# A change to a kernel

A Trainium2 kernel in raw Bass. Each change is traced through the code before it is run; then its result is given, and at the end why.

## The inputs

The reference program's inputs, by name, type and shape:

~~~text
x: float32 [512, 512]
src: int32 [8192]
dst: int32 [8192]
edge_attr_8: float32 [8192, 8]
L0_gnn_Wq: float32 [512, 512]
L0_gnn_bq: float32 [512]
L0_gnn_Wk: float32 [512, 512]
L0_gnn_bk: float32 [512]
L0_gnn_Wv: float32 [512, 512]
L0_gnn_bv: float32 [512]
L0_gnn_Wo: float32 [512, 512]
L0_gnn_bo: float32 [512]
L0_gnn_ln1_g: float32 [512]
L0_gnn_ln1_b: float32 [512]
L0_gnn_ln2_g: float32 [512]
L0_gnn_ln2_b: float32 [512]
L0_gnn_W1: float32 [512, 1024]
L0_gnn_b1: float32 [1024]
L0_gnn_W2: float32 [1024, 512]
L0_gnn_b2: float32 [512]
L1_gnn_W_l: float32 [512, 512]
L1_gnn_b_l: float32 [512]
L1_gnn_W_r: float32 [512, 512]
L1_gnn_gamma: float32 [512]
L1_gnn_beta: float32 [512]
L2_gnn_W1: float32 [512, 1024]
L2_gnn_b1: float32 [1024]
L2_gnn_W2: float32 [1024, 512]
L2_gnn_b2: float32 [512]
L3_gnn_eps: float32 []
L3_gnn_W1: float32 [512, 512]
L3_gnn_b1: float32 [512]
L3_gnn_W2: float32 [512, 512]
L3_gnn_b2: float32 [512]
L3_gnn_gamma: float32 [512]
L3_gnn_beta: float32 [512]
~~~

## The kernel

This version passes the check below. Parts that the changes do not touch are left out, as marked.

~~~python
# ... lines 1 to 3 stand in the diff
ALU = mybir.AluOpType
# ... lines 5 to 10 stand in the diff
U32 = mybir.dt.uint32
P = 128
N = 512
D = 512
F = 1024
H = 8
DH = D // H
E = 8192
NT = N // P
FT = F // P
ET = E // P
BS = 16
NB = N // BS
BT = 3
# ... lines 25 to 34 left out
TINY = 1e-37
COLS = {}
for _name, _tiles in (("bq", NT), ("bk", NT), ("ln1_g", NT), ("ln1_b", NT), ("ln2_g", NT), ("ln2_b", NT),
                      ("b1_0", FT), ("b_l", NT), ("gamma1", NT), ("beta1", NT), ("b1_2", FT), ("b1_3", NT)):
# ... lines 39 to 65 stand in the diff
        idx_src = sb("idx_src", [P, ET], I32)
        idx_dst = sb("idx_dst", [P, ET], I32)
        src_i = sb("src_i", [P, ET], I32)
        src_f = sb("src_f", [P, ET])
# ... lines 70 to 76 left out
        ident = sb("ident", [P, P])
        ident_b = sb("ident_b", [P, P], BF16)
        before = sb("before", [P, P])
        loop_i = sb("loop_i", [P, P])
# ... lines 81 to 95 left out
        gin_c = sb("gin_c", [P, 1])
# ... lines 97 to 102 left out
        dinv_c = sb("dinv_c", [P, NT])
# ... lines 104 to 115 left out
        c2 = wslot[:, 0, :, :]
# ... lines 117 to 120 left out
        rcnt_bc = wpart_f[:, 0:N]
        dinv_bc = wpart_f[:, N:2 * N]
        srec = z_sb[:, :, :].rearrange("p t n -> p (t n)")[:, GT * H:GT * (H + REC)].rearrange(
            "p (g r) -> p g r", r=REC)
        wide_b = wide[:, :, :].rearrange("p a n -> p (a n)").bitcast(BF16)
        w_ring = wide_b[:, 0:2 * BT * 3 * P].rearrange("p (s k c) -> p s k c", s=2 * BT, k=3)
        d_ring = wide_b[:, 2 * BT * 3 * P:2 * BT * (3 * P + N)].rearrange("p (s n) -> p s n", s=2 * BT)
        no_edge = wide_b[:, 0:NT * N].rearrange("p (t n) -> p t n", t=NT)
# ... lines 129 to 142 stand in the diff
        def rowp(name):
            return row_bc[:, ROWS.index(name), :]
        bank = [ctx.enter_context(nc.psum_tensor(f"bank{i}", [P, 512], F32)) for i in range(8)]
# ... lines 146 to 153 stand in the diff
            "rows_made", "tiles_made",
# ... lines 155 to 166 stand in the diff
            sp.wait_ge(S["bias_in"], 16)
            sp.dma_start(x_sb[:, :, :], k_major(x)).then_inc(S["x_in"], 16)
            sp.dma_start(wslot[:, 0, :, :], k_major(wq)).then_inc(S["wq_in"], 16)
            sp.dma_start(wslot[:, 1, :, :], k_major(wk)).then_inc(S["wk_in"], 16)
            sp.dma_start(wslot[:, 2, :, :], k_major(wv)).then_inc(S["wv_in"], 16)
            sp.dma_start(row_bc[:, 0, :], rows[0:1, :].partition_broadcast(P)).then_inc(S["bv_in"], 16)
            sp.wait_ge(S["empties"], 1)
            def clear():
                sp.dma_start(sorted_d[:, :].rearrange("(p s g) r -> p s (g r)", p=P, s=4),
                             empty.unsqueeze(1).broadcast_to([P, 4, GT * REC // 4])).then_inc(S["cleared"], 16)
            clear()
            sp.wait_ge(S["cleared"], 16)
            sp.sem_inc(S["table_ready"], 1)
            sp.dma_start(wslot[:, 3, :, :], k_major(wo)).then_inc(S["wo_in"], 16)
            sp.wait_ge(S["turned"], NT)
            sp.wait_ge(S["earlier_ready"], 1)
            rounds = sp.value_load(rounds_i[0:1, 0:1], min_val=1, max_val=E // CAP + 1)
            with nc.sync.Fori(0, rounds) as r:
                sp.wait_ge(S["round_built"], r + 1)
                sp.wait_ge(S["scattered"], 16 * ET * r + 16 * ET)
                sp.dma_start(srec.rearrange("p g r -> p (g r)"),
                             sorted_d[:, :].rearrange("(p g) r -> p (g r)", p=P)).then_inc(S["srec_in"], 16)
                sp.wait_ge(S["srec_in"], 16 * r + 16)
                clear()
                sp.wait_ge(S["cleared"], 16 * r + 32)
                sp.sem_inc(S["table_ready"], 1)
            sp.wait_ge(S["round_built"], rounds + 1)
            sp.wait_ge(S["b_ready"], rounds * NB + 2)
            for n in range(1, len(ROWS)):
# ... lines 196 to 211 stand in the diff
            sp.wait_ge(S["out_done"], 16 * NT)
        @block.gpsimd
        def _(pool):
            nc.gpsimd.memset(empty, -1.0).then_inc(S["empties"], 1)
            nc.gpsimd.iota(iota_i[:, :], [[1, N]], base=0, channel_multiplier=0).then_inc(S["pool_order"], 1)
            nc.gpsimd.memset(keep, 1.0).then_inc(S["kept"], 1)
            nc.gpsimd.memset(ident[:, :], 0.0).then_inc(S["pool_order"], 1)
            nc.gpsimd.memset(ones[:, :], 1.0).then_inc(S["pool_order"], 1)
            pool.wait_ge(S["pool_order"], 3)
            nc.gpsimd.affine_select(out=ident[:, :], in_=ident[:, :], compare_op=ALU.not_equal, fill=1.0,
                                    base=0, pattern=[[-1, P]], channel_multiplier=1).then_inc(S["consts"], 1)
            nc.gpsimd.affine_select(out=before[:, :], in_=ones[:, :], compare_op=ALU.is_gt, fill=0.0,
                                    base=0, pattern=[[1, P]], channel_multiplier=-1).then_inc(S["consts"], 1)
# ... lines 225 to 232 left out
            with nc.gpsimd.Fori(0, rounds) as r:
# ... lines 234 to 242 left out
                pool.sem_inc(S["rest_steps"], 1)
                def split(n, ins):
                    ins.then_inc(S["rest_steps"], 1)
                    pool.wait_ge(S["rest_steps"], r * 7 + 2 * n)
                    pool.sem_inc(S["rest_steps"], 1)
# ... lines 248 to 251 left out
                nc.gpsimd.tensor_tensor(wpart[:, f, 2, :], wrest[:, f, :], wpart[:, f, 1, :], ALU.subtract
                                        ).then_inc(S["rest_split"], 1)
                with nc.gpsimd.Fori(0, NB // 2) as i:
                    for u in range(2):
                        pool.wait_ge(S["b_out"], r * NB + i * 2 + (u + 3))
                        part = stage[:, u, :]
                        at = bass.ds(i * (2 * BS) + u * BS, BS)
                        nc.gpsimd.tensor_tensor(c2[:, :, at], c2[:, :, at],
                                                part[:, NT * P:].rearrange("p (t i) -> p t i", i=BS), ALU.add)
                        nc.gpsimd.tensor_tensor(big[:, :, at], big[:, :, at],
                                                part[:, 0:NT * P].rearrange("p (a i) -> p a i", i=BS), ALU.add
                                                ).then_inc(S["b_ready"], 1)
            pool.wait_ge(S["b_ready"], rounds * NB + 2)
            for h in range(H):
                for t in range(NT if h < H - 1 else NT // 2):
# ... lines 267 to 288 stand in the diff
            act.dma_start(idx_dst[:, :], dst.rearrange("(p t) -> p t", p=P)).then_inc(S["dst_in"], 16)
            act.dma_start(att_b[:, :, :], bias.rearrange("(p t) h -> p t h", p=P)).then_inc(S["bias_in"], 16)
            act.dma_start(col[:, :], cols).then_inc(S["cols_in"], 16)
            act.dma_start(gin_c[:, :], eps.rearrange("(a b) -> a b", a=1).partition_broadcast(P)
                          ).then_inc(S["eps_in"], 16)
            def ln_std(n, t):
                act.wait_ge(S["ln_var"], n * NT + t + 1)
                nc.scalar.activation(std[:, t:t + 1], mv[:, t, 1:2], ACT.Sqrt, bias=eps_c[:, 0:1]
                                     ).then_inc(S["ln_std"], 1)
            def ln_relu(n, to, done):
                for t in range(NT):
                    ln_std(n, t)
# ... lines 301 to 313 stand in the diff
            nc.scalar.activation(rec[:, :, 2:REC], att_b[:, :, :], ACT.Exp).then_inc(S["weights_exp"], 1)
            act.wait_ge(S["eps_column"], 1)
            ln_relu(0, h_sb, "h_ready")
            for t in range(NT):
                ln_std(1, t)
# ... lines 319 to 325 stand in the diff
                nc.scalar.activation(q_t[:, t, :], bank[4 + t][:, :], ACT.Identity, bias=bq8[:, t:t + 1],
                                     scale=DH ** -0.5).then_inc(S["q_ready"], 1)
            for t in range(NT):
                act.wait_ge(S["k_mm"], t + 1)
                nc.scalar.activation(k_t[:, t, :], bank[t][:, :], ACT.Identity, bias=colp("bk", t)
# ... lines 331 to 335 left out
            with nc.scalar.Fori(0, rounds) as r:
                with nc.scalar.Fori(0, NB // 2) as i:
                    for u in range(2):
# ... lines 339 to 341 left out
                        nc.scalar.copy(stage[:, u, 0:NT * P], bank[4 + u][:, :]).then_inc(S["b_out"], 1)
            def exps(h):
                for t in range(NT):
                    act.wait_ge(S["lowered"], h * NT + t + 1)
                    nc.scalar.activation(score[h % 3][:, t, :], score[h % 3][:, t, :], ACT.Exp
                                         ).then_inc(S["e_ready"], 1)
            for h in range(H):
                for t in range(NT):
                    act.wait_ge(S["st_mm"], h * NT + t + 1)
                    if h >= 3:
                        act.wait_ge(S["p_ready"], (h - 3) * NT + t + 1)
                    if h == 0:
                        act.wait_ge(S["b_ready"], rounds * NB + 2)
                    nc.scalar.copy(score[h % 3][:, t, :], bank[t][:, :]).then_inc(S["score_ready"], 1)
                if h == 0:
                    for t in range(NT):
                        act.wait_ge(S["c2_turned"], t + 1)
                        nc.scalar.copy(c1[:, t, :], bank[4 + t][:, :]).then_inc(S["c1_ready"], 1)
                if h >= 2:
                    exps(h - 2)
            exps(H - 2)
            exps(H - 1)
# ... lines 364 to 379 stand in the diff
                                     ).then_inc(S["lin1_ready"], 1)
                act.wait_ge(S["bn_var"], t + 1)
                nc.scalar.activation(std[:, t:t + 1], mv[:, t, 1:2], ACT.Sqrt, bias=eps_c[:, 0:1]
                                     ).then_inc(S["bn_std"], 1)
                act.wait_ge(S["bn_coef"], t + 1)
# ... lines 385 to 393 stand in the diff
                nc.scalar.activation(z_sb[:, t, :], bank[4 + t][:, :], ACT.Identity, scale=dinv_c[:, t:t + 1]
                                     ).then_inc(S["gcn2_ready"], 1)
# ... lines 396 to 405 stand in the diff
        @block.vector
        def _(dve):
            order = [0]
            def link(ins):
                order[0] += 1
                ins.then_inc(S["vector_order"], 1)
                dve.wait_ge(S["vector_order"], order[0])
            def mark(ins):
                order[0] += 1
# ... lines 415 to 420 stand in the diff
            def ln_coef(n, t, divided=False):
                c = slice(t, t + 1)
                dve.wait_ge(S["ln_std"], n * NT + t + 1)
                link(nc.vector.reciprocal(rstd[:, c], std[:, c]))
                if divided:
                    link(nc.vector.tensor_tensor(rstd[:, c], rstd[:, c], dinv_c[:, c], ALU.mult))
                nc.vector.scalar_tensor_tensor(out=shift[:, c], in0=mv[:, t, 0:1], scalar=-1.0, in1=rstd[:, c],
                                               op0=ALU.mult, op1=ALU.mult).then_inc(S["ln_coef"], 1)
            def ln_plain(n, t, source):
                dve.wait_ge(S["ln_coef"], n * NT + t + 1)
                nc.vector.tensor_scalar(z_sb[:, t, :], source[:, t, :], rstd[:, t:t + 1], shift[:, t:t + 1],
                                        ALU.mult, ALU.add).then_inc(S["z_ready"], 1)
# ... lines 433 to 474 left out
            def make_rows(base):
                at = [0]
# ... lines 477 to 510 left out
            half = NT * H // 2
# ... lines 512 to 565 left out
            nc.vector.tensor_reduce(deg[:, :], c2, AX.X, ALU.add).then_inc(S["deg_ready"], 1)
# ... lines 567 to 602 left out
            for n in range(H + 3):
# ... lines 604 to 609 left out
                if n == H + 1:
                    for t in range(NT // 2, NT):
                        dve.wait_ge(S["e_ready"], (H - 1) * NT + t + 1)
                        p = big[:, t * H + H - 1, :]
                        nc.vector.tensor_tensor(p, score[(H - 1) % 3][:, t, :], p, ALU.mult
                                                ).then_inc(S["last_p_ready"], 1)
                if n == H + 2:
                    dve.wait_ge(S["deg_mm"], 1)
                    nc.vector.tensor_copy(dinv_bc[:, :], bank[0][:, :]).then_inc(S["deg_ready"], 1)
# ... lines 619 to 624 left out
            settle()
            for t in range(NT):
                dve.wait_ge(S["wo_mm"], t + 1)
                link(nc.vector.tensor_tensor(h_sb[:, t, :], bank[4 + t][:, :], h_sb[:, t, :], ALU.add))
                moments(t, h_sb, "ln_var")
# ... lines 630 to 658 stand in the diff
                moments(t, z_sb, "bn_var")
                dve.wait_ge(S["bn_std"], t + 1)
                link(nc.vector.reciprocal(rstd[:, c], std[:, c]))
                link(nc.vector.tensor_tensor(rstd[:, c], rstd[:, c], colp("gamma1", t), ALU.mult))
                link(nc.vector.scalar_tensor_tensor(out=shift[:, c], in0=mv[:, t, 0:1], scalar=-1.0,
# ... lines 664 to 692 stand in the diff
                link(nc.vector.tensor_tensor(h_sb[:, t, :], bank[4 + t][:, :], rowp("b2_3"), ALU.add))
                moments(t, h_sb, "ln_var")
                dve.wait_ge(S["ln_var"], 6 * NT + t + 1)
                mark(nc.vector.scalar_tensor_tensor(out=z_sb[:, t, :], in0=h_sb[:, t, :], scalar=mv[:, t, 0:1],
                                                    in1=rowp("gamma3"), op0=ALU.subtract, op1=ALU.mult))
# ... lines 698 to 703 left out
        def _(pe):
            def tile(ap, t):
                return ap[:, t * P:(t + 1) * P]
            def turn(source, first, done):
                for c in range(NT):
                    for t in range(NT):
                        last = nc.tensor.transpose(tile(bank[first + c], t), tile(source[:, t, :], c), ident[:, :])
                    last.then_inc(S[done], 1)
            def turn_by_row(source, first, ready, base, done):
                for t in range(NT):
                    pe.wait_ge(S[ready], base + t + 1)
                    for c in range(NT):
# ... lines 716 to 729 stand in the diff
                        if ready and m == 0:
                            pe.wait_ge(S[ready], base + k + 1)
                        last = nc.tensor.matmul(bank[b][:, :], tile(a, m), r, start=(k == 0),
                                                stop=(k == len(lhs) - 1))
                    last.then_inc(S[done], 1)
            def ks(a, n=NT):
                return [a[:, k, :] for k in range(n)]
            lo, hi = (0, 1, 2, 3), (4, 5, 6, 7)
# ... lines 738 to 744 left out
            pe.wait_ge(S["wq_in"], 16)
            pe.wait_ge(S["earlier_ready"], 1)
            product(hi, ks(wslot[:, 0, :, :]), ks(t_sb), "q_mm", "t_ready")
            pe.wait_ge(S["wk_in"], 16)
            product(lo, ks(wslot[:, 1, :, :]), ks(t_sb), "k_mm")
            pe.wait_ge(S["wv_in"], 16)
# ... lines 751 to 755 left out
            with nc.tensor.Fori(0, rounds) as r:
                with nc.tensor.Fori(0, NB // 2) as i:
                    for u in range(2):
                        pe.wait_ge(S["b_out"], r * NB + i * 2 + (u + 1))
                        for q in range(BT):
                            slot = u * BT + q
                            pe.wait_ge(S["wd_ready"], r * GT + i * (2 * BT) + (slot + 1))
                            for j in range(NT):
                                to = tile(d_ring[:, slot, :], j)
# ... lines 765 to 768 left out
                                last = nc.tensor.matmul(bank[6 + u][:, j * BS:(j + 1) * BS], to, own_hot[:, bass.ds(i * (2 * BT) + slot, 1), :],
# ... lines 770 to 786 left out
            def peaks_turned(h):
# ... lines 788 to 792 left out
                for t in range(NT):
                    last = nc.tensor.transpose(tile(bank[4], t), tile(peak[:, 2 * (h % 2), :], t), ident[:, :])
# ... lines 795 to 801 left out
            def weighted(h):
# ... lines 803 to 807 left out
                for m in range(NT):
                    o = bank[6 + h % 2][:, m * (DH + 1):(m + 1) * (DH + 1)]
                    for t in range(NT):
                        last = nc.tensor.matmul(o, tile(big[:, t * H + h, :], m), v_sb[:, t, h, :],
                                                start=(t == 0), stop=(t == NT - 1))
                last.then_inc(S["pv_mm"], 1)
            for n in range(H + 3):
# ... lines 815 to 822 left out
                if n == H + 1:
                    pe.wait_ge(S["score_ready"], H * NT)
                    for k in range(NT):
                        last = nc.tensor.matmul(bank[0][:, :], ones[:, :], c1[:, k, :], start=(k == 0),
                                                stop=(k == NT - 1))
                    last.then_inc(S["deg_mm"], 1)
            pe.wait_ge(S["deg_ready"], 2)
            pe.wait_ge(S["att_ready"], H)
            turn(z_sb, 0, "turned")
# ... lines 832 to 848 stand in the diff
                    last = nc.tensor.transpose(tile(bank[4 + c], t), tile(bn_t[:, t, :], c), ident[:, :])
# ... lines 850 to 873 stand in the diff
    from concourse.bass_utils import run_bass_kernel_spmd
    def as_cols(*vectors):
        return np.ascontiguousarray(np.concatenate([np.asarray(v).reshape(-1, P) for v in vectors]).T)
# ... lines 877 to 901 left out
~~~

## The check

Each version is built for the chip and then run in the instruction-level simulator with its race detector on. The run must end, and the outputs must be finite and agree with the reference within bounds. A version can fail by a data race, a semaphore race, a deadlock, NaN or inf, wrong values, a read of memory that it has not written, or a refusal by the build. The simulator fills memory that was never written with NaN and refuses most reads of bytes that still belong to an earlier tile.

## Change 1, to the kernel above

~~~diff
--- before.py
+++ after.py
@@ -1,3 +1,4 @@
+from collections import namedtuple
 from contextlib import ExitStack
 import concourse.bass as bass
 from concourse import mybir
@@ -5,6 +6,7 @@
 ACT = mybir.ActivationFunctionType
 AX = mybir.AxisListType
 F32 = mybir.dt.float32
+F32R = mybir.dt.float32r
 BF16 = mybir.dt.bfloat16
 F16 = mybir.dt.float16
 I32 = mybir.dt.int32
@@ -39,27 +41,32 @@
     COLS[_name] = (sum(t for _, t in COLS.values()), _tiles)
 N_COLS = sum(t for _, t in COLS.values())
 ROWS = ("bv", "bo", "b2_0", "b2_2", "b2_3", "gamma3", "beta3")
+Place = namedtuple("Place", ("full", "rounded"))
 def gnn_kernel(nc, x, src, dst, bias, eps, cols, rows, wq, wk, wv, wo, w1_0, w2_0,
                wl_t, wr_t, w1_2, w2_2, w1_3t, w2_3t, out):
     ctx = ExitStack()
     with ctx:
         def sb(name, shape, dt=F32):
             return ctx.enter_context(nc.sbuf_tensor(name, shape, dt))
+        def sb_rounded(name, shape):
+            at = nc.sbuf_base
+            assert at % 32 == 0
+            return sb(name, shape), nc.alloc_sbuf_tensor_at(name + "_rounded", shape, F32R, offset=at)
         def sem(name):
             return ctx.enter_context(nc.semaphore(name))
         def k_major(w):
             return w.rearrange("(k p) n -> p k n", p=P)
         x_sb = sb("x_sb", [P, NT, D])
-        h_sb = sb("h_sb", [P, NT, D])
-        z_sb = sb("z_sb", [P, NT, D])
-        t_sb = sb("t_sb", [P, NT, N])
-        q_t = sb("q_t", [P, NT, N])
-        k_t = sb("k_t", [P, NT, N])
-        v_sb = sb("v_sb", [P, NT, H, DH + 1])
+        h_sb, h_sb_r = sb_rounded("h_sb", [P, NT, D])
+        z_sb, z_sb_r = sb_rounded("z_sb", [P, NT, D])
+        t_sb, t_sb_r = sb_rounded("t_sb", [P, NT, N])
+        q_t, q_t_r = sb_rounded("q_t", [P, NT, N])
+        k_t, k_t_r = sb_rounded("k_t", [P, NT, N])
+        v_sb, v_sb_r = sb_rounded("v_sb", [P, NT, H, DH + 1])
         c1 = sb("c1", [P, NT, N])
-        wide = sb("wide", [P, FT, N])
-        big = sb("big", [P, NT * H, N])
-        wslot = sb("wslot", [P, 4, NT, D])
+        wide, wide_r = sb_rounded("wide", [P, FT, N])
+        big, big_r = sb_rounded("big", [P, NT * H, N])
+        wslot, wslot_r = sb_rounded("wslot", [P, 4, NT, D])
         row_bc = sb("row_bc", [P, len(ROWS), D])
         col = sb("col", [P, N_COLS])
         bq8 = sb("bq8", [P, NT])
@@ -129,14 +136,24 @@
         peak = wide[:, 2:6, :]
         diag = wide[:, 6:8, :].rearrange("p s (t c) -> p s t c", t=NT)
         score = [t_sb, wslot[:, 1, :, :], wslot[:, 2, :, :]]
-        w1_0s = big[:, 0:8, :].rearrange("p (k a) n -> p k (a n)", a=2)
-        w2_0s = big[:, 8:16, :]
-        wl_s, wr_s = big[:, 16:20, :], big[:, 20:24, :]
-        w1_3s, w2_3s = big[:, 24:28, :], big[:, 28:32, :]
         bn_t = wide[:, NT:, :]
-        w1_2s = wslot[:, 0:2, :, :].rearrange("p s (k a) n -> p (s k) (a n)", a=2)
-        w2_2s = wslot[:, 2:4, :, :].rearrange("p s k n -> p (s k) n")
-        c1_loop, c2_loop = q_t, k_t
+        def both(view, full, rounded):
+            return Place(view(full), view(rounded))
+        h_at = both(lambda a: a[:, :, :], h_sb, h_sb_r)
+        z_at = both(lambda a: a[:, :, :], z_sb, z_sb_r)
+        t_at = both(lambda a: a[:, :, :], t_sb, t_sb_r)
+        spare_at = both(lambda a: a[:, :, :, :].rearrange("p t h d -> p (t h d)")[:, 0:NT * D].rearrange(
+            "p (t n) -> p t n", t=NT), v_sb, v_sb_r)
+        t_lo = both(lambda a: a[:, 3, :, :], wslot, wslot_r)
+        wide_at = both(lambda a: a[:, :, :], wide, wide_r)
+        wide_lo = both(lambda a: a[:, 1:3, :, :].rearrange("p s t n -> p (s t) n"), wslot, wslot_r)
+        c1_hi, c1_lo = both(lambda a: a[:, :, :], q_t, q_t_r), both(lambda a: a[:, :, :], k_t, k_t_r)
+        c2_hi = both(lambda a: a[:, NT:, :], wide, wide_r)
+        c2_lo = both(lambda a: a[:, 0, :, :], wslot, wslot_r)
+        def unit(n):
+            return both(lambda a: a[:, n * FT:(n + 1) * FT, :], big, big_r)
+        weights = {"w1_0": (unit(0), unit(1)), "w2_0": (unit(2), unit(3)), "w_lr": (unit(0), unit(1)),
+                   "w1_2": (unit(2), unit(3)), "w2_2": (unit(0), unit(1)), "w_3": (unit(2), unit(3))}
         def colp(name, t):
             a, _ = COLS[name]
             return col[:, a + t:a + t + 1]
@@ -146,8 +163,11 @@
         sorted_d = nc.dram_tensor("sorted_records", [GT * P, REC], F32)
         S = {name: sem(name) for name in (
             "x_in", "src_in", "dst_in", "bias_in", "cols_in", "rows_in", "eps_in",
-            "wq_in", "wk_in", "wv_in", "wo_in", "w1_0_in", "w2_0_in", "wl_in", "wr_in",
-            "w1_2_in", "w2_2_in", "w1_3_in", "w2_3_in", "srec_in", "cleared", "scattered", "out_done",
+            "wq_in", "wk_in", "wv_in", "wo_in",
+            "w1_0_in", "w1_0_hi", "w1_0_lo", "w2_0_in", "w2_0_hi", "w2_0_lo", "w_lr_in", "w_lr_hi", "w_lr_lo",
+            "w1_2_in", "w1_2_hi", "w1_2_lo", "w2_2_in", "w2_2_hi", "w2_2_lo", "w_3_in", "w_3_hi", "w_3_lo",
+            "hi_ready", "lo_ready", "mean_lo", "base_ready", "rcnt_ready", "dinv_ready", "mean_c1_ready",
+            "gcn_c1_ready", "c2_hi_ready", "mean_ready", "srec_in", "cleared", "scattered", "out_done",
             "vector_order", "scalar_order", "pool_order",
             "consts", "kept", "eps_column", "bias_col", "empties", "ln_var", "ln_std", "ln_coef", "h_ready", "z_ready",
             "edge_sums", "edge_bases", "bias_top", "bias_top_all", "bias_low", "rec_ready", "weights_exp",
@@ -155,12 +175,18 @@
             "turned", "t_ready", "q_mm", "q_ready", "k_mm", "k_ready", "v_mm", "v_ready",
             "c1_ready", "no_edge_ready", "bv_in", "earlier_ready", "index_steps", "split_steps", "round_built", "table_ready", "scatter_open", "b_out", "row_moved",
             "peak_steps", "peaks", "peak_mm", "diag_steps", "diag_ready", "floor_mm", "lowered", "wd_ready", "wd_used", "b_mm", "b_ready",
-            "st_mm", "score_ready", "e_ready", "p_ready", "last_p_ready", "rest_steps", "rest_split", "pv_mm", "att_ready", "bigfree", "wslotfree",
+            "st_mm", "score_ready", "e_ready", "p_ready", "last_p_ready", "rest_steps", "rest_split", "pv_mm", "att_ready",
             "wo_mm", "x1h_ready", "ff1_mm", "ff1_ready", "ff2_mm",
-            "deg_mm", "deg_std", "deg_ready", "c1i_ready", "loop_steps", "c2_turned", "c2_ready", "h_base",
+            "deg_mm", "deg_std", "deg_ready", "loop_steps", "c2_turned", "c2_ready", "h_base",
             "agg1_mm", "agg1_ready", "lin1_mm", "lin1_ready", "bn_var", "bn_std", "bn_coef", "bn_ready",
             "back_mm", "y_ready", "agg2_mm", "agg2_ready", "gcn1_mm", "gcn1_ready", "gcn2_mm", "gcn2_ready",
             "agg2b_mm", "agg3_mm", "agg3_ready", "gin1_mm", "gin1_ready", "gin2_mm", "out_ready")}
+        parts_at = {}
+        for name, tiles in (("ff_in", NT), ("ff_mid", FT), ("h1", NT), ("mean", NT), ("h1_t", NT), ("y", NT),
+                            ("gcn_in", NT), ("gcn_mid", FT), ("gcn_out", NT), ("h3", NT), ("gin_in", NT),
+                            ("gin_mid", NT)):
+            parts_at[name] = parts_at.get("end", 0)
+            parts_at["end"] = parts_at[name] + tiles
         block = ctx.enter_context(nc.Block())
         @block.sync
         def _(sp):
@@ -196,16 +222,25 @@
                 sp.dma_start(row_bc[:, n, :], rows[n:n + 1, :].partition_broadcast(P)
                              ).then_inc(S["rows_in"], 16)
             sp.wait_ge(S["pv_mm"], H)
-            sp.dma_start(w1_0s, k_major(w1_0)).then_inc(S["w1_0_in"], 16)
-            sp.dma_start(w2_0s, k_major(w2_0)).then_inc(S["w2_0_in"], 16)
-            sp.dma_start(wl_s, k_major(wl_t)).then_inc(S["wl_in"], 16)
-            sp.dma_start(wr_s, k_major(wr_t)).then_inc(S["wr_in"], 16)
-            sp.dma_start(w1_3s, k_major(w1_3t)).then_inc(S["w1_3_in"], 16)
-            sp.dma_start(w2_3s, k_major(w2_3t)).then_inc(S["w2_3_in"], 16)
-            sp.wait_ge(S["c2_ready"], NT)
-            sp.dma_start(w1_2s, k_major(w1_2)).then_inc(S["w1_2_in"], 16)
-            sp.wait_ge(S["wo_mm"], NT)
-            sp.dma_start(w2_2s, k_major(w2_2)).then_inc(S["w2_2_in"], 16)
+            def load(name, matrix, half=None):
+                to = weights[name][0].full
+                if half is not None:
+                    to = to[:, half * NT:(half + 1) * NT, :]
+                elif matrix.shape[1] == F:
+                    to = to.rearrange("p (k a) n -> p k (a n)", a=2)
+                sp.dma_start(to, k_major(matrix)).then_inc(S[name + "_in"], 16)
+            load("w1_0", w1_0)
+            load("w2_0", w2_0)
+            sp.wait_ge(S["ff1_mm"], FT)
+            load("w_lr", wl_t, 0)
+            load("w_lr", wr_t, 1)
+            sp.wait_ge(S["ff2_mm"], NT)
+            load("w1_2", w1_2)
+            sp.wait_ge(S["lin1_mm"], NT)
+            load("w2_2", w2_2)
+            sp.wait_ge(S["gcn1_mm"], FT)
+            load("w_3", w1_3t, 0)
+            load("w_3", w2_3t, 1)
             for t in range(NT):
                 sp.wait_ge(S["out_ready"], t + 1)
                 sp.dma_start(out[t * P:(t + 1) * P, :], z_sb[:, t, :]).then_inc(S["out_done"], 16)
@@ -267,22 +302,60 @@
                     pool.wait_ge(S["e_ready"], h * NT + t + 1)
                     p = big[:, t * H + h, :]
                     nc.gpsimd.tensor_tensor(p, score[h % 3][:, t, :], p, ALU.mult).then_inc(S["p_ready"], 1)
+            order = [0]
+            def link(ins):
+                order[0] += 1
+                ins.then_inc(S["loop_steps"], 1)
+                pool.wait_ge(S["loop_steps"], order[0])
+            def weight_lo(name, loaded=16):
+                lo, hi = weights[name]
+                for q in range(4):
+                    part = slice(q * FT // 4, (q + 1) * FT // 4)
+                    pool.wait_ge(S[name + "_hi"], q + 1)
+                    nc.gpsimd.tensor_tensor(lo.rounded[:, part, :], lo.full[:, part, :], hi.full[:, part, :],
+                                            ALU.subtract).then_inc(S[name + "_lo"], 1)
+            def c1_parts(row, done):
+                for t in range(NT):
+                    link(nc.gpsimd.tensor_tensor(c1_lo.full[:, t, :], c1[:, t, :], row[:, :], ALU.mult))
+                    link(nc.gpsimd.tensor_scalar(c1_hi.rounded[:, t, :], c1_lo.full[:, t, :], 1.0, None, ALU.mult))
+                    nc.gpsimd.tensor_tensor(c1_lo.rounded[:, t, :], c1_lo.full[:, t, :], c1_hi.full[:, t, :],
+                                            ALU.subtract).then_inc(S[done], 1)
             pool.wait_ge(S["eps_in"], 16)
-            nc.gpsimd.tensor_scalar(gin_c[:, :], gin_c[:, :], 1.0, None, ALU.add).then_inc(S["loop_steps"], 1)
+            link(nc.gpsimd.tensor_scalar(gin_c[:, :], gin_c[:, :], 1.0, None, ALU.add))
+            link(nc.gpsimd.tensor_scalar(loop_i[:, :], ident[:, :], gin_c[:, 0:1], None, ALU.mult))
+            pool.wait_ge(S["c1_ready"], NT)
+            for t in range(NT):
+                d = slice(t * P, (t + 1) * P)
+                nc.gpsimd.tensor_tensor(c2[:, t, d], c2[:, t, d], loop_i[:, :], ALU.add
+                                        ).then_inc(S["c2_ready"], 1)
+            weight_lo("w1_0")
+            pool.wait_ge(S["z_ready"], 2 * NT)
+            for t in range(NT):
+                link(nc.gpsimd.tensor_tensor(h_sb[:, t, :], h_sb[:, t, :], rowp("b2_0"), ALU.add))
+                nc.gpsimd.tensor_tensor(h_sb[:, t, :], h_sb[:, t, :], x_sb[:, t, :], ALU.add
+                                        ).then_inc(S["base_ready"], 1)
+            weight_lo("w2_0")
             pool.wait_ge(S["st_mm"], H * NT)
-            pool.wait_ge(S["loop_steps"], 1)
-            nc.gpsimd.tensor_scalar(loop_i[:, :], ident[:, :], gin_c[:, 0:1], None, ALU.mult
-                                    ).then_inc(S["loop_steps"], 1)
-            nc.gpsimd.tensor_copy(c2_loop[:, :, :], c2).then_inc(S["loop_steps"], 1)
-            pool.wait_ge(S["c1_ready"], NT)
-            nc.gpsimd.tensor_copy(c1_loop[:, :, :], c1[:, :, :]).then_inc(S["loop_steps"], 1)
-            pool.wait_ge(S["loop_steps"], 4)
+            pool.wait_ge(S["rcnt_ready"], 1)
+            c1_parts(rcnt_bc, "mean_c1_ready")
+            weight_lo("w_lr")
+            for t in range(NT):
+                pool.wait_ge(S["hi_ready"], parts_at["mean"] + t + 1)
+                nc.gpsimd.tensor_tensor(wide_lo.rounded[:, t, :], wide_lo.full[:, t, :], wide[:, t, :],
+                                        ALU.subtract).then_inc(S["mean_lo"], 1)
+            pool.wait_ge(S["agg1_mm"], NT)
             for t in range(NT):
                 d = slice(t * P, (t + 1) * P)
-                nc.gpsimd.tensor_tensor(c2_loop[:, t, d], c2_loop[:, t, d], loop_i[:, :], ALU.add
+                link(nc.gpsimd.tensor_tensor(c1[:, t, d], c1[:, t, d], ident[:, :], ALU.add))
+            pool.wait_ge(S["dinv_ready"], 2)
+            c1_parts(dinv_bc, "gcn_c1_ready")
+            weight_lo("w1_2")
+            weight_lo("w2_2")
+            weight_lo("w_3")
+            pool.wait_ge(S["c2_hi_ready"], NT)
+            for t in range(NT):
+                nc.gpsimd.tensor_tensor(c2_lo.rounded[:, t, :], c2[:, t, :], c2_hi.full[:, t, :], ALU.subtract
                                         ).then_inc(S["c2_ready"], 1)
-                nc.gpsimd.tensor_tensor(c1_loop[:, t, d], c1_loop[:, t, d], ident[:, :], ALU.add
-                                        ).then_inc(S["c1i_ready"], 1)
         @block.scalar
         def _(act):
             act.dma_start(idx_src[:, :], src.rearrange("(p t) -> p t", p=P)).then_inc(S["src_in"], 16)
@@ -301,13 +374,17 @@
                     act.wait_ge(S["ln_coef"], n * NT + t + 1)
                     nc.scalar.activation(to[:, t, :], x_sb[:, t, :], ACT.Relu, bias=shift[:, t:t + 1],
                                          scale=rstd[:, t:t + 1]).then_inc(S[done], 1)
-            def to_t(done, banks, gain=None, offset=None):
+            def weight_hi(name, q):
+                part = slice(q * FT // 4, (q + 1) * FT // 4)
+                lo, hi = weights[name]
+                nc.scalar.copy(hi.rounded[:, part, :], lo.full[:, part, :]).then_inc(S[name + "_hi"], 1)
+            def to_t(done, banks, to=t_sb, gain=None, offset=None):
                 for t in range(NT):
                     act.wait_ge(S["turned"], done + t + 1)
                     kw = {}
                     if gain:
                         kw = dict(bias=colp(offset, t), scale=colp(gain, t))
-                    nc.scalar.activation(t_sb[:, t, :], bank[banks + t][:, :], ACT.Identity, **kw
+                    nc.scalar.activation(to[:, t, :], bank[banks + t][:, :], ACT.Identity, **kw
                                          ).then_inc(S["t_ready"], 1)
             act.wait_ge(S["bias_low"], 1)
             act.wait_ge(S["empties"], 1)
@@ -319,7 +396,7 @@
             act.wait_ge(S["cols_in"], 16)
             nc.scalar.mul(bq8[:, :], col[:, COLS["bq"][0]:COLS["bq"][0] + NT], DH ** -0.5
                           ).then_inc(S["scalar_order"], 1)
-            to_t(0, 0, "ln1_g", "ln1_b")
+            to_t(0, 0, t_sb, "ln1_g", "ln1_b")
             act.wait_ge(S["scalar_order"], 1)
             for t in range(NT):
                 act.wait_ge(S["q_mm"], t + 1)
@@ -364,16 +441,28 @@
             to_t(NT, 0)
             for t in range(NT):
                 ln_std(2, t)
+                if t == 0:
+                    act.wait_ge(S["w1_0_in"], 16)
+                    weight_hi("w1_0", 0)
+                if t < NT - 1:
+                    weight_hi("w1_0", t + 1)
             nc.scalar.activation(dinv_c[:, :], deg[:, :], ACT.Sqrt, bias=1.0).then_inc(S["deg_std"], 1)
-            to_t(2 * NT, 0, "ln2_g", "ln2_b")
+            to_t(2 * NT, 0, t_lo.full, "ln2_g", "ln2_b")
             act.wait_ge(S["deg_ready"], 3)
             nc.scalar.activation(dinv_bc[:, :], dinv_bc[:, :], ACT.Sqrt, bias=1.0).then_inc(S["deg_std"], 1)
             for f in range(FT):
                 act.wait_ge(S["ff1_mm"], f + 1)
-                nc.scalar.activation(wide[:, f, :], bank[(4 + f) % 8][:, :], ACT.Silu, bias=colp("b1_0", f)
+                nc.scalar.activation(wide_lo.full[:, f, :], bank[(4 + f) % 8][:, :], ACT.Silu, bias=colp("b1_0", f)
                                      ).then_inc(S["ff1_ready"], 1)
+                if f == 0:
+                    act.wait_ge(S["w2_0_in"], 16)
+                if f < 4:
+                    weight_hi("w2_0", f)
             ln_relu(3, h_sb, "h_ready")
-            to_t(3 * NT, 4)
+            for t in range(NT):
+                act.wait_ge(S["agg1_mm"], t + 1)
+                nc.scalar.copy(wide_lo.full[:, t, :], bank[t][:, :]).then_inc(S["mean_ready"], 1)
+            to_t(3 * NT, 4, t_lo.full)
             for t in range(NT):
                 act.wait_ge(S["lin1_mm"], t + 1)
                 nc.scalar.activation(z_sb[:, t, :], bank[t][:, :], ACT.Identity, bias=colp("b_l", t)
@@ -385,9 +474,12 @@
                 nc.scalar.activation(bn_t[:, t, :], z_sb[:, t, :], ACT.Relu, bias=shift[:, t:t + 1],
                                      scale=rstd[:, t:t + 1]).then_inc(S["bn_ready"], 1)
             ln_relu(4, z_sb, "y_ready")
+            for t in range(NT):
+                act.wait_ge(S["agg2_mm"], t + 1)
+                nc.scalar.copy(t_lo.full[:, t, :], bank[t][:, :]).then_inc(S["agg2_ready"], 1)
             for f in range(FT):
                 act.wait_ge(S["gcn1_mm"], f + 1)
-                nc.scalar.activation(wide[:, f, :], bank[(4 + f) % 8][:, :], ACT.Relu, bias=colp("b1_2", f)
+                nc.scalar.activation(wide_lo.full[:, f, :], bank[(4 + f) % 8][:, :], ACT.Relu, bias=colp("b1_2", f)
                                      ).then_inc(S["gcn1_ready"], 1)
             for t in range(NT):
                 act.wait_ge(S["gcn2_mm"], t + 1)
@@ -396,10 +488,10 @@
             ln_relu(5, h_sb, "h_ready")
             for t in range(NT):
                 act.wait_ge(S["agg3_mm"], t + 1)
-                nc.scalar.copy(t_sb[:, t, :], bank[4 + t][:, :]).then_inc(S["agg3_ready"], 1)
+                nc.scalar.copy(z_sb[:, t, :], bank[4 + t][:, :]).then_inc(S["agg3_ready"], 1)
             for t in range(NT):
                 act.wait_ge(S["gin1_mm"], t + 1)
-                nc.scalar.activation(wide[:, t, :], bank[t][:, :], ACT.Relu, bias=colp("b1_3", t)
+                nc.scalar.activation(wide_lo.full[:, t, :], bank[t][:, :], ACT.Relu, bias=colp("b1_3", t)
                                      ).then_inc(S["gin1_ready"], 1)
             for t in range(NT):
                 ln_std(6, t)
@@ -415,6 +507,23 @@
                 ins.then_inc(S["vector_order"], 1)
             def settle():
                 dve.wait_ge(S["vector_order"], order[0])
+            split_tiles = [0]
+            def split_hi(name, t, whole, hi):
+                assert split_tiles[0] == parts_at[name] + t
+                split_tiles[0] += 1
+                nc.vector.tensor_copy(hi.rounded[:, t, :], whole.full[:, t, :]).then_inc(S["hi_ready"], 1)
+            def split_lo(name, t, whole, hi, lo=None):
+                dve.wait_ge(S["hi_ready"], parts_at[name] + t + 1)
+                to = whole if lo is None else lo
+                nc.vector.tensor_tensor(to.rounded[:, t, :], whole.full[:, t, :], hi.full[:, t, :], ALU.subtract
+                                        ).then_inc(S["lo_ready"], 1)
+            def weight_hi(name, loaded=16):
+                lo, hi = weights[name]
+                dve.wait_ge(S[name + "_in"], loaded)
+                for q in range(4):
+                    part = slice(q * FT // 4, (q + 1) * FT // 4)
+                    nc.vector.tensor_copy(hi.rounded[:, part, :], lo.full[:, part, :]
+                                          ).then_inc(S[name + "_hi"], 1)
             def moments(t, source, done):
                 link(nc.vector.bn_stats(stats[:, t, :], source[:, t, :]))
                 nc.vector.bn_aggr(mv[:, t, :], stats[:, t, :]).then_inc(S[done], 1)
@@ -630,29 +739,42 @@
                 ln_coef(2, t)
                 ln_plain(2, t, h_sb)
             for t in range(NT):
-                link(nc.vector.tensor_tensor(h_sb[:, t, :], h_sb[:, t, :], rowp("b2_0"), ALU.add))
-                mark(nc.vector.tensor_tensor(h_sb[:, t, :], h_sb[:, t, :], x_sb[:, t, :], ALU.add))
+                dve.wait_ge(S["t_ready"], 2 * NT + t + 1)
+                split_hi("ff_in", t, t_lo, t_at)
+                split_lo("ff_in", t, t_lo, t_at)
             dve.wait_ge(S["deg_ready"], 2)
             nc.vector.tensor_single_scalar(rcnt_bc[:, :], dinv_bc[:, :], 1.0, ALU.max).then_inc(S["deg_ready"], 1)
             dve.wait_ge(S["deg_ready"], 3)
-            link(nc.vector.reciprocal(rcnt_bc[:, :], rcnt_bc[:, :]))
+            nc.vector.reciprocal(rcnt_bc[:, :], rcnt_bc[:, :]).then_inc(S["rcnt_ready"], 1)
+            for f in range(FT):
+                dve.wait_ge(S["ff1_ready"], f + 1)
+                split_hi("ff_mid", f, wide_lo, wide_at)
+                split_lo("ff_mid", f, wide_lo, wide_at)
             dve.wait_ge(S["deg_std"], 2)
-            mark(nc.vector.reciprocal(dinv_bc[:, :], dinv_bc[:, :]))
-            mark(nc.vector.reciprocal(dinv_c[:, :], dinv_c[:, :]))
-            settle()
-            for t in range(NT):
+            nc.vector.reciprocal(dinv_bc[:, :], dinv_bc[:, :]).then_inc(S["dinv_ready"], 1)
+            nc.vector.reciprocal(dinv_c[:, :], dinv_c[:, :]).then_inc(S["dinv_ready"], 1)
+            for t in range(NT):
+                dve.wait_ge(S["base_ready"], t + 1)
                 dve.wait_ge(S["ff2_mm"], t + 1)
                 link(nc.vector.tensor_tensor(x_sb[:, t, :], bank[4 + t][:, :], h_sb[:, t, :], ALU.add))
                 moments(t, x_sb, "ln_var")
                 ln_coef(3, t)
-            for t in range(NT):
-                dve.wait_ge(S["agg1_mm"], t + 1)
-                nc.vector.tensor_tensor(wide[:, t, :], bank[t][:, :], rcnt_bc[:, :], ALU.mult
-                                        ).then_inc(S["agg1_ready"], 1)
-            dve.wait_ge(S["h_ready"], 2 * NT)
+                dve.wait_ge(S["h_ready"], NT + t + 1)
+                split_hi("h1", t, h_at, z_at)
+                split_lo("h1", t, h_at, z_at, spare_at)
+                if t == NT - 2:
+                    weight_hi("w_lr", 32)
+            for t in range(NT):
+                dve.wait_ge(S["mean_ready"], t + 1)
+                split_hi("mean", t, wide_lo, wide_at)
+            for t in range(NT):
+                dve.wait_ge(S["t_ready"], 3 * NT + t + 1)
+                split_hi("h1_t", t, t_lo, t_at)
+                split_lo("h1_t", t, t_lo, t_at)
             for t in range(NT):
                 mark(nc.vector.tensor_tensor(x_sb[:, t, :], x_sb[:, t, :], h_sb[:, t, :], ALU.add))
             settle()
+            weight_hi("w1_2")
             for t in range(NT):
                 c = slice(t, t + 1)
                 dve.wait_ge(S["lin1_ready"], t + 1)
@@ -664,29 +786,56 @@
                                                     in1=rstd[:, c], op0=ALU.mult, op1=ALU.mult))
                 nc.vector.tensor_tensor(shift[:, c], shift[:, c], colp("beta1", t), ALU.add
                                         ).then_inc(S["bn_coef"], 1)
-            for t in range(NT + 1):
+            for t in range(NT + 2):
                 if t < NT:
                     dve.wait_ge(S["back_mm"], t + 1)
                     link(nc.vector.tensor_tensor(x_sb[:, t, :], bank[4 + t][:, :], x_sb[:, t, :], ALU.add))
                     moments(t, x_sb, "ln_var")
-                if t >= 1:
+                if 1 <= t < NT + 1:
                     ln_coef(4, t - 1, divided=True)
-            for t in range(NT):
-                dve.wait_ge(S["agg2_mm"], t + 1)
-                nc.vector.tensor_tensor(t_sb[:, t, :], bank[t][:, :], dinv_bc[:, :], ALU.mult
-                                        ).then_inc(S["agg2_ready"], 1)
+                if t >= 2:
+                    dve.wait_ge(S["y_ready"], t - 1)
+                    split_hi("y", t - 2, z_at, spare_at)
+                    split_lo("y", t - 2, z_at, spare_at)
+            for t in range(NT):
+                dve.wait_ge(S["agg2_ready"], t + 1)
+                split_hi("gcn_in", t, t_lo, t_at)
+                split_lo("gcn_in", t, t_lo, t_at)
+            weight_hi("w2_2")
+            for f in range(FT):
+                dve.wait_ge(S["gcn1_ready"], f + 1)
+                split_hi("gcn_mid", f, wide_lo, wide_at)
+                split_lo("gcn_mid", f, wide_lo, wide_at)
+            weight_hi("w_3", 32)
+            for t in range(NT):
+                dve.wait_ge(S["gcn2_ready"], t + 1)
+                split_hi("gcn_out", t, z_at, spare_at)
+                split_lo("gcn_out", t, z_at, spare_at)
+            dve.wait_ge(S["c2_ready"], NT)
+            for t in range(NT):
+                nc.vector.tensor_copy(c2_hi.rounded[:, t, :], c2[:, t, :]).then_inc(S["c2_hi_ready"], 1)
             for t in range(NT):
                 dve.wait_ge(S["agg2b_mm"], t + 1)
-                link(nc.vector.scalar_tensor_tensor(out=h_sb[:, t, :], in0=bank[t][:, :], scalar=dinv_c[:, t:t + 1],
-                                                    in1=rowp("b2_2"), op0=ALU.mult, op1=ALU.add))
+                link(nc.vector.tensor_tensor(h_sb[:, t, :], bank[t][:, :], rowp("b2_2"), ALU.add))
                 link(nc.vector.scalar_tensor_tensor(out=x_sb[:, t, :], in0=h_sb[:, t, :], scalar=0.0,
                                                     in1=x_sb[:, t, :], op0=ALU.max, op1=ALU.add))
                 moments(t, x_sb, "ln_var")
                 ln_coef(5, t)
+                dve.wait_ge(S["h_ready"], 2 * NT + t + 1)
+                split_hi("h3", t, h_at, t_at)
+                split_lo("h3", t, h_at, t_at)
             dve.wait_ge(S["h_ready"], 3 * NT)
             for t in range(NT):
                 mark(nc.vector.tensor_tensor(x_sb[:, t, :], x_sb[:, t, :], rowp("beta3"), ALU.add))
             settle()
+            for t in range(NT):
+                dve.wait_ge(S["agg3_ready"], t + 1)
+                split_hi("gin_in", t, z_at, spare_at)
+                split_lo("gin_in", t, z_at, spare_at)
+            for t in range(NT):
+                dve.wait_ge(S["gin1_ready"], t + 1)
+                split_hi("gin_mid", t, wide_lo, wide_at)
+                split_lo("gin_mid", t, wide_lo, wide_at)
             for t in range(NT):
                 c = slice(t, t + 1)
                 dve.wait_ge(S["gin2_mm"], t + 1)
@@ -716,14 +865,43 @@
                         last = nc.tensor.transpose(tile(bank[first + c], t), tile(source[:, t, :], c), ident[:, :])
                         if t == NT - 1:
                             last.then_inc(S[done], 1)
-            def product_by_row(banks, lhs, rhs, ready, base, done):
+            def halves(hi, lo, n=NT):
+                return [(hi.rounded[:, k, :], lo.rounded[:, k, :]) for k in range(n)]
+            def reads(name, n=NT, lo_ready="lo_ready"):
+                at = parts_at[name]
+                return [(at + k + 1, lo_ready, at + k + 1 - (at if lo_ready != "lo_ready" else 0)) for k in range(n)]
+            def product_by_row(banks, lhs, rhs, ready, done):
                 for k, (a, r) in enumerate(zip(lhs, rhs)):
-                    pe.wait_ge(S[ready], base + k + 1)
+                    pe.wait_ge(S["hi_ready"], ready[k][0])
                     for m, b in enumerate(banks):
-                        last = nc.tensor.matmul(bank[b][:, :], tile(a, m), r, start=(k == 0),
+                        nc.tensor.matmul(bank[b][:, :], tile(a[0], m), r[0], start=(k == 0), stop=False)
+                    pe.wait_ge(S[ready[k][1]], ready[k][2])
+                    for m, b in enumerate(banks):
+                        nc.tensor.matmul(bank[b][:, :], tile(a[0], m), r[1], start=False, stop=False)
+                        last = nc.tensor.matmul(bank[b][:, :], tile(a[1], m), r[0], start=False,
                                                 stop=(k == len(lhs) - 1))
                         if k == len(lhs) - 1:
                             last.then_inc(S[done], 1)
+            def product_in_parts(banks, lhs, rhs, ready, done):
+                for m, b in enumerate(banks):
+                    for k, (a, r) in enumerate(zip(lhs, rhs)):
+                        if ready and m == 0:
+                            pe.wait_ge(S["hi_ready"], ready[k][0])
+                        nc.tensor.matmul(bank[b][:, :], tile(a[0], m), r[0], start=(k == 0), stop=False)
+                    for k, (a, r) in enumerate(zip(lhs, rhs)):
+                        if ready and m == 0:
+                            pe.wait_ge(S[ready[k][1]], ready[k][2])
+                        nc.tensor.matmul(bank[b][:, :], tile(a[0], m), r[1], start=False, stop=False)
+                        last = nc.tensor.matmul(bank[b][:, :], tile(a[1], m), r[0], start=False,
+                                                stop=(k == len(lhs) - 1))
+                    last.then_inc(S[done], 1)
+            def weight(name, n=FT):
+                pe.wait_ge(S[name + "_hi"], 4)
+                pe.wait_ge(S[name + "_lo"], 4)
+                lo, hi = weights[name]
+                if n == NT:
+                    lo, hi = (Place(*(v.rearrange("p (k a) n -> p k (a n)", a=2) for v in a)) for a in (lo, hi))
+                return halves(hi, lo, n)
             def product(banks, lhs, rhs, done, ready=None, base=0):
                 for m, b in enumerate(banks):
                     for k, (a, r) in enumerate(zip(lhs, rhs)):
@@ -832,17 +1010,13 @@
             pe.wait_ge(S["wo_in"], 16)
             product(hi, ks(t_sb), ks(wslot[:, 3, :, :]), "wo_mm", "t_ready", NT)
             turn_by_row(z_sb, 0, "z_ready", NT, "turned")
-            pe.wait_ge(S["w1_0_in"], 16)
-            product(hi + lo, ks(w1_0s), ks(t_sb), "ff1_mm", "t_ready", 2 * NT)
-            pe.wait_ge(S["w2_0_in"], 16)
-            product(hi, ks(wide, FT), ks(w2_0s, FT), "ff2_mm", "ff1_ready")
-            product_by_row(lo, ks(h_sb), ks(c1), "h_ready", NT, "agg1_mm")
+            product_in_parts(hi + lo, weight("w1_0", NT), halves(t_at, t_lo), reads("ff_in"), "ff1_mm")
+            product_in_parts(hi, halves(wide_at, wide_lo, FT), weight("w2_0"), reads("ff_mid", FT), "ff2_mm")
+            pe.wait_ge(S["mean_c1_ready"], NT)
+            product_by_row(lo, halves(z_at, spare_at), halves(c1_hi, c1_lo), reads("h1"), "agg1_mm")
             pe.wait_ge(S["ln_coef"], 4 * NT)
             turn(h_sb, 4, "turned")
-            pe.wait_ge(S["agg1_ready"], NT)
-            pe.wait_ge(S["t_ready"], 4 * NT)
-            pe.wait_ge(S["wl_in"], 16)
-            pe.wait_ge(S["wr_in"], 16)
+            w_lr = weight("w_lr")
             def back(t):
                 pe.wait_ge(S["bn_ready"], t + 1)
                 for c in range(NT):
@@ -850,24 +1024,25 @@
                     if t == NT - 1:
                         last.then_inc(S["back_mm"], 1)
             for m in range(NT):
-                product([m], [a[:, m * P:(m + 1) * P] for a in ks(wl_s) + ks(wr_s)], ks(wide) + ks(t_sb), "lin1_mm")
+                if m == 0:
+                    pe.wait_ge(S["mean_ready"], NT)
+                product_in_parts([m], [(tile(a, m), tile(b, m)) for a, b in w_lr],
+                                 halves(wide_at, wide_lo) + halves(t_at, t_lo),
+                                 reads("mean", NT, "mean_lo") + reads("h1_t") if m == 0 else None, "lin1_mm")
                 if m >= 1:
                     back(m - 1)
             back(NT - 1)
-            pe.wait_ge(S["c1i_ready"], NT)
-            product_by_row(lo, ks(z_sb), ks(c1_loop), "y_ready", 0, "agg2_mm")
-            pe.wait_ge(S["w1_2_in"], 16)
-            pe.wait_ge(S["agg2_ready"], NT)
-            product(hi + lo, ks(w1_2s), ks(t_sb), "gcn1_mm")
-            pe.wait_ge(S["w2_2_in"], 16)
-            product(hi, ks(wide, FT), ks(w2_2s, FT), "gcn2_mm", "gcn1_ready")
-            product(lo, ks(c1_loop), ks(z_sb), "agg2b_mm", "gcn2_ready")
-            pe.wait_ge(S["c2_ready"], NT)
-            product_by_row(hi, ks(h_sb), ks(c2_loop), "h_ready", 2 * NT, "agg3_mm")
-            pe.wait_ge(S["w1_3_in"], 16)
-            product(lo, ks(w1_3s), ks(t_sb), "gin1_mm", "agg3_ready")
-            pe.wait_ge(S["w2_3_in"], 16)
-            product(hi, ks(wide), ks(w2_3s), "gin2_mm", "gin1_ready")
+            pe.wait_ge(S["gcn_c1_ready"], NT)
+            product_by_row(lo, halves(spare_at, z_at), halves(c1_hi, c1_lo), reads("y"), "agg2_mm")
+            product_in_parts(hi + lo, weight("w1_2", NT), halves(t_at, t_lo), reads("gcn_in"), "gcn1_mm")
+            product_in_parts(hi, halves(wide_at, wide_lo, FT), weight("w2_2"), reads("gcn_mid", FT), "gcn2_mm")
+            product_in_parts(lo, halves(c1_hi, c1_lo), halves(spare_at, z_at), reads("gcn_out"), "agg2b_mm")
+            pe.wait_ge(S["c2_hi_ready"], NT)
+            pe.wait_ge(S["c2_ready"], 2 * NT)
+            product_by_row(hi, halves(t_at, h_at), halves(c2_hi, c2_lo), reads("h3"), "agg3_mm")
+            w_3 = weight("w_3")
+            product_in_parts(lo, w_3[:NT], halves(spare_at, z_at), reads("gin_in"), "gin1_mm")
+            product_in_parts(hi, halves(wide_at, wide_lo), w_3[NT:], reads("gin_mid"), "gin2_mm")
 def kernel(**inputs):
     import numpy as np
     import concourse.bacc as bacc
~~~

### Trace

1. Hunks in order.
   - Imports, F32R and `Place`; `sb_rounded` lays a second F32R handle over h_sb, z_sb, t_sb, q_t, k_t, v_sb, wide, big and wslot.
   - Views: t_lo is wslot[3], wide_lo is wslot[1:3], c2_hi is wide[4:8], c2_lo is wslot[0], spare_at is v_sb, and weights sit in four units of big.
   - Semaphores: per-weight `_in`/`_hi`/`_lo`, plus hi_ready, lo_ready, mean_lo and others; `parts_at` gives tile offsets.
   - Sync: staged loads.
   - Pool: c2 diagonal in place, base sums, weight lo parts, c1 parts, mean lo parts, c2 lo.
   - Scalar: weight hi parts, outputs to wide_lo and t_lo, mean copies.
   - Vector: `split_hi`/`split_lo` phases.
   - Tensor: three-term products with waits on hi_ready and lo_ready or mean_lo.

2. Aliases. `at = nc.sbuf_base` is read before `sb(name, shape)` is evaluated in the return, and the rounded tensor takes `offset=at` with the same shape and a 4-byte dtype. The names match the same bytes if sbuf_base is the next address; the assert on 32 supports that. v_sb holds 4*8*65 = 2080 words per partition and spare_at takes 2048, inside it. The rounded handles add no space.

3. Weight slots. w1_0 loads unit 0 after `sp.wait_ge(S["pv_mm"], H)`, and w_lr loads unit 0 after ff1_mm 8. w1_2 goes to unit 2 after ff2_mm 4, w2_2 to unit 0 after lin1_mm 4, w_3 to unit 2 after gcn1_mm 8. The hi parts wait for the load, so they follow the same readers. Each unit is free when refilled.

4. Counts of the weight parts. Scalar w1_0: t=0 gives quarters 0 and 1, t=1 gives 2, t=2 gives 3, total 4. w2_0: f=0..3, total 4. Vector's `weight_hi` gives 4 each. Pool waits q+1 and gives 4. `weight()` waits 4 and 4. w_lr and w_3 load twice, and vector waits 32. These agree.

5. Does the in-place c2 diagonal race with the transposes or the degree reduction? Pool waits c1_ready NT, which follows c2_turned, so PE has finished reading c2. The reduction into deg stands ahead of the heads loop on vector; the lowered work whose chain feeds e_ready is left out, so that link rests on unseen lines. Nothing printed shows a race.

6. Base sums on pool: `pool.wait_ge(S["z_ready"], 2 * NT)` means ln_plain(2, t) has read all of h_sb. rowp("b2_0") needs rows_in; vector's earlier wait on it is in left-out lines. Vector reads h_sb[t] only after base_ready t+1, and scalar's ln_relu(3) overwrites it only after ln_coef(3,t), which follows that read.

7. Feed-forward. to_t(2*NT) writes wslot[3], last read by wo, whose wo_mm gates the data. Vector splits into t_sb. ff1 writes banks 4..7 then 0..3; scalar reads `bank[(4 + f) % 8]` into wide_lo[f]. ff2's first product waits hi_ready 5..12 at m=0. Bank 4 is written after hi_ready 5, which follows ff1_ready 1; banks 5..7 come after all eight waits. Closed.

8. `parts_at` by hand: ff_in 0, ff_mid 4, h1 12, mean 16, h1_t 20, y 24, gcn_in 28, gcn_mid 32, gcn_out 40, h3 44, gin_in 48, gin_mid 52. split_hi order on vector follows exactly this, and its assert `split_tiles[0] == parts_at[name] + t` holds at every call.

9. Does lo_ready keep the same count? `split_lo` is the only place that increments it. ff_in brings it to 4, ff_mid to 12, h1 to 16. PE's waits there are 1..4, 5..12, 13..16, so all are met.

10. Mean phase. Vector runs only `split_hi("mean", t, wide_lo, wide_at)`, taking hi_ready to 20. The lo part is made on pool with `ALU.subtract).then_inc(S["mean_lo"], 1)`, so lo_ready stays at 16. reads("mean", NT, "mean_lo") subtracts `at`, giving mean_lo waits 1..4, which pool meets.

11. h1_t phase. Vector runs `split_hi("h1_t", ...)` and `split_lo("h1_t", ...)` for t=0..3. hi_ready goes 21..24, but lo_ready goes 17..20. PE uses reads("h1_t") with the default name, so the third entry is `at + k + 1 - 0` = 21, 22, 23, 24. At m=0, k=4 of lin1 the second inner loop executes `pe.wait_ge(S["lo_ready"], 21)` while the counter can be only 20.

12. Can a later split lift the counter before PE moves? Vector's next steps are the x_sb adds, `weight_hi("w1_2")`, then `dve.wait_ge(S["lin1_ready"], 1)`. lin1_ready comes from scalar after `act.wait_ge(S["lin1_mm"], t + 1)`, and lin1_mm's first increment is on the last matmul of this very m=0 product. The next lo_ready increment is split_lo("y", 0), which needs y_ready, hence ln_coef(4), hence back_mm, which PE issues after lin1. So PE waits for vector, vector for scalar, scalar for PE.

13. Could an unseen line give the four missing increments? lo_ready is a name this diff introduces, so unchanged left-out lines cannot name it, and every changed line is printed. Nothing does.

14. Is something earlier met first? agg1 needs mean_c1_ready: pool waits rcnt_ready, made by vector before ff_mid, and ff2 needs w2_0_lo, which pool makes before c1_parts. No earlier cycle. q_t and k_t are overwritten after st_mm H*NT. z_sb is written for h1 after ff2_mm, past its transposes. Scalar's mean copies into wide_lo follow agg1_mm, past ff2. PE's turn into banks 4..7 waits ln_coef 16, after vector's reads.

15. The remaining phases carry the same offset of 4: y would be waited for at 25..28 against 21..24. They are never reached.

16. Operand legality: pool touches SBUF only, PSUM reads are on scalar and vector, and both operands of the new matmuls are F32R written through rounded names. No refusal appears in the printed lines.

17. Weighing: the lo_ready shortfall holds on every schedule, while the order of c2 and rows_in against pool is only unproven in hidden lines. The forecast is that the run stops in the lin1 product with the tensor engine waiting for lo_ready 21 at a value of 20.

Verdict before the run: it deadlocks (chance of passing: 3 in 100).

### Result

The version read memory that it had not written, or went out of bounds.

~~~text
RuntimeError: Attempt to read data for sbuf tensor big (id: 22) accessed memory that's potentially conflicting with
  - big_rounded_56 (line 54, 
~~~

## Trying a fix

The message, cut after "line 54,", refuses a read through big of bytes held by big_rounded_56; line 54 is the alias allocation in sb_rounded. Scalar's weight_hi writes hi.rounded of w1_0, unit 1 of big. After w1_0_hi, Pool's weight_lo reads those bytes as hi.full, likely the refused read. The line naming hi.full sets it off: two handles at one address are still two owners. The repair must read each rounded part through the handle that wrote it, viewed as F32; bitcast does that without another tensor. The same slip stands in c1_parts, the mean_lo subtraction, the c2_lo subtraction and split_lo. Separately, steps 10 to 12 hold: mean adds 4 to hi_ready and none to lo_ready, so later reads need thresholds NT lower.

~~~diff
--- before.py
+++ after.py
@@ -313,5 +313,6 @@
                     part = slice(q * FT // 4, (q + 1) * FT // 4)
                     pool.wait_ge(S[name + "_hi"], q + 1)
-                    nc.gpsimd.tensor_tensor(lo.rounded[:, part, :], lo.full[:, part, :], hi.full[:, part, :],
+                    nc.gpsimd.tensor_tensor(lo.rounded[:, part, :], lo.full[:, part, :],
+                                            hi.rounded[:, part, :].bitcast(F32),
                                             ALU.subtract).then_inc(S[name + "_lo"], 1)
             def c1_parts(row, done):
@@ -319,5 +320,6 @@
                     link(nc.gpsimd.tensor_tensor(c1_lo.full[:, t, :], c1[:, t, :], row[:, :], ALU.mult))
                     link(nc.gpsimd.tensor_scalar(c1_hi.rounded[:, t, :], c1_lo.full[:, t, :], 1.0, None, ALU.mult))
-                    nc.gpsimd.tensor_tensor(c1_lo.rounded[:, t, :], c1_lo.full[:, t, :], c1_hi.full[:, t, :],
+                    nc.gpsimd.tensor_tensor(c1_lo.rounded[:, t, :], c1_lo.full[:, t, :],
+                                            c1_hi.rounded[:, t, :].bitcast(F32),
                                             ALU.subtract).then_inc(S[done], 1)
             pool.wait_ge(S["eps_in"], 16)
@@ -342,5 +344,6 @@
             for t in range(NT):
                 pool.wait_ge(S["hi_ready"], parts_at["mean"] + t + 1)
-                nc.gpsimd.tensor_tensor(wide_lo.rounded[:, t, :], wide_lo.full[:, t, :], wide[:, t, :],
+                nc.gpsimd.tensor_tensor(wide_lo.rounded[:, t, :], wide_lo.full[:, t, :],
+                                        wide_at.rounded[:, t, :].bitcast(F32),
                                         ALU.subtract).then_inc(S["mean_lo"], 1)
             pool.wait_ge(S["agg1_mm"], NT)
@@ -355,5 +358,6 @@
             pool.wait_ge(S["c2_hi_ready"], NT)
             for t in range(NT):
-                nc.gpsimd.tensor_tensor(c2_lo.rounded[:, t, :], c2[:, t, :], c2_hi.full[:, t, :], ALU.subtract
+                nc.gpsimd.tensor_tensor(c2_lo.rounded[:, t, :], c2[:, t, :],
+                                        c2_hi.rounded[:, t, :].bitcast(F32), ALU.subtract
                                         ).then_inc(S["c2_ready"], 1)
         @block.scalar
@@ -516,5 +520,6 @@
                 dve.wait_ge(S["hi_ready"], parts_at[name] + t + 1)
                 to = whole if lo is None else lo
-                nc.vector.tensor_tensor(to.rounded[:, t, :], whole.full[:, t, :], hi.full[:, t, :], ALU.subtract
+                nc.vector.tensor_tensor(to.rounded[:, t, :], whole.full[:, t, :],
+                                        hi.rounded[:, t, :].bitcast(F32), ALU.subtract
                                         ).then_inc(S["lo_ready"], 1)
             def weight_hi(name, loaded=16):
@@ -870,5 +875,6 @@
             def reads(name, n=NT, lo_ready="lo_ready"):
                 at = parts_at[name]
-                return [(at + k + 1, lo_ready, at + k + 1 - (at if lo_ready != "lo_ready" else 0)) for k in range(n)]
+                skipped = at if lo_ready != "lo_ready" else NT if at > parts_at["mean"] else 0
+                return [(at + k + 1, lo_ready, at + k + 1 - skipped) for k in range(n)]
             def product_by_row(banks, lhs, rhs, ready, done):
                 for k, (a, r) in enumerate(zip(lhs, rhs)):
~~~

Every rounded high part is now read through the handle that wrote it, and full reads elsewhere follow full writes. For h1_t the lo_ready waits become 17 to 20, for y 21 to 24, matching split_lo. The risks are that bitcast on a rounded view is refused, that the subtraction overwriting its own input under the other handle is refused, or that a race or value fault was hidden. The counts look sound, so passing is somewhat likelier than failing. Chance of passing: 60 in 100.

The patched version passed the check.

The pass confirms the two repairs together on the simulator; the patched version was not run on a chip. The five `bitcast(F32)` reads touch the same bytes in the same order, so they only satisfy the handle rule. The `skipped` term cures a real hang, with waits 17 to 20 for `h1_t`. Nothing of the change is given up. No run tested either part alone, and the hang was never reached in a run.

## Why change 1 failed

The deciding rule comes from the message and the stated check: bytes belong to the handle that last wrote them, and most reads through another handle are refused. Matching addresses and semaphores do not help. Before the change each of these buffers had a single handle. On this fault only the checker objects, since the code's semaphore already orders write before read (not run on a chip).

The `lo_ready` shortfall is a separate hang that would stop a chip too, by the code's counts. Its rule is that a wait's threshold must count only the increments made on that semaphore.

The trace in hindsight. Step 2 stopped short. It found that "The names match the same bytes" and closed, without asking under which name each byte was last written before a read. Step 16 looked at rounded names only for matmul operands, so its close, "No refusal appears in the printed lines", is false: `weight_lo` reads `hi.full` after `hi.rounded` was written. Step 14 searched for an earlier failure only among waits and the order of reuse.

The hang of steps 10 to 13 recounts correctly. It stands later in the run, so the simulator never reached it. The patched version does not have it: `skipped` is NT for every name placed after `mean`. Step 17 ranked it first only because the handle conflict was missed.

To carry over. Where a change lays a second tensor handle over existing bytes, check for every read that it goes through the handle that last wrote those bytes, besides checking address and order.
